# Graph network blocks: attention, gated relational, GAT and basis convolutions

A Trainium2 kernel in raw Bass, and a series of changes to it. Each change is traced through the code, then its result is given.

The kernel passes 96 nodes of 512 features through four graph blocks on one core, with a separate program per engine and counting semaphores as the only order between them. In the second block the Sync engine streams basis tiles into eight `ring` slots. Over two rounds of four tiles the Tensor engine multiplies them into `bank[0]` and `bank[1]`, the Scalar engine copies the products out, and the Tensor engine contracts them into `bank[2]`. During the second of its two layers the GPSIMD engine also prepares edge chunks in two slots of `src_c` and `work`, which the Tensor engine sums into `bank[6]` and `bank[7]`. The GAT block then projects the nodes in halves, with bias rows spread over the nodes by `pick` products and kept in `bvec`, while the Vector and Scalar engines form the softmax and the Tensor engine applies its weights.

## The inputs

The reference program's inputs, by name, type and shape:

~~~text
x: float32 [96, 512]
src: int32 [1536]
dst: int32 [1536]
edge_type_2: int32 [1536]
edge_type_8: int32 [1536]
edge_weight: float32 [1536]
L0_gnn_Wq: float32 [512, 512]
L0_gnn_Wk: float32 [512, 512]
L0_gnn_Wv: float32 [512, 512]
L0_gnn_bq: float32 [512]
L0_gnn_bk: float32 [512]
L0_gnn_bv: float32 [512]
L1_gnn_basis1: float32 [30, 512, 512]
L1_gnn_att1: float32 [2, 30]
L1_gnn_gate_w1: float32 [2, 512, 1]
L1_gnn_root1: float32 [512, 512]
L1_gnn_bias1: float32 [512]
L1_gnn_basis2: float32 [30, 512, 512]
L1_gnn_att2: float32 [2, 30]
L1_gnn_gate_w2: float32 [2, 512, 1]
L1_gnn_root2: float32 [512, 512]
L1_gnn_bias2: float32 [512]
L2_gnn_W1: float32 [512, 1024]
L2_gnn_a_src1: float32 [4, 256]
L2_gnn_a_dst1: float32 [4, 256]
L2_gnn_b1: float32 [1024]
L2_gnn_W2: float32 [1024, 1024]
L2_gnn_a_src2: float32 [4, 256]
L2_gnn_a_dst2: float32 [4, 256]
L2_gnn_b2: float32 [1024]
L2_gnn_Wfc: float32 [1024, 512]
L2_gnn_bfc: float32 [512]
L3_gnn_basis0: float32 [4, 512, 512]
L3_gnn_comp0: float32 [8, 4]
L3_gnn_bias0: float32 [512]
L3_gnn_loop0: float32 [512, 512]
L3_gnn_basis1: float32 [4, 512, 512]
L3_gnn_comp1: float32 [8, 4]
L3_gnn_bias1: float32 [512]
L3_gnn_loop1: float32 [512, 512]
~~~

## The kernel

This version passes the check below. Parts that the changes do not touch are left out, as marked.

~~~python
from contextlib import ExitStack
import concourse.bass as bass
from concourse import mybir
F32 = mybir.dt.float32
BF16 = mybir.dt.bfloat16
I32 = mybir.dt.int32
ALU = mybir.AluOpType
ACT = mybir.ActivationFunctionType
X = mybir.AxisListType.X
N = 96
D = 512
E = 1536
P = 128
EC = E // P
KC = D // P
HEADS, HD = 8, 64
NB, NR = 30, 2
BLOCKS = 4
BP = NB * BLOCKS
GROUPS, STEPS = 4, 4
TILE = BLOCKS * GROUPS * STEPS
TILES = D // TILE
HALVES = 2
SLOTS = 8
LOOP_TILES = SLOTS // HALVES
GH, GC = 4, 256
GD = GH * GC
ET, EB = 8, 4
EPS = 1e-5
ABSENT = -1e30
ROW_BV, ROW_L1B, ROW_B1, ROW_B2, ROW_BFC, ROW_L3B = 0, 1, 3, 5, 7, 8
ROWS = 10
def gnn_blocks(nc, io, out):
    with ExitStack() as ctx:
        def sb(name, shape, dt=F32):
            return ctx.enter_context(nc.sbuf_tensor(name, shape, dt))
        def sem(name):
            return ctx.enter_context(nc.semaphore(name))
# ... lines 39 to 85 left out
        is_type = sb("is_type", [P, EC, ET])
        typed = sb("typed", [P, EC, EB, ET])
        coef = sb("coef", [P, EC, 2, EB])
        work = sb("work", [P, 2, 2 * EB * N])
        score = work[0:N, 0, 0:GH * N].rearrange("p (g s) -> p g s", g=GH)
# ... lines 91 to 93 left out
        expand = work[0:2 * NR, 1, GH * N + GC:GH * N + GC + BP].rearrange("p (b k) -> p b k", b=NB)
        avec_rows = work[0:LOOP_TILES].rearrange("p a f -> p (a f)")[:, 2 * N:16 * N].rearrange(
            "p (i f) -> p i f", i=2)[:, :, 0:D]
        al = sb("al", [N, 2, GH])
# ... lines 98 to 100 left out
        bank = [ctx.enter_context(nc.psum_tensor(f"bank{i}", [P, D], F32)) for i in range(8)]
# ... lines 102 to 104 left out
        conv_w = [[ring[:, slot, c * 4 * D:(c + 1) * 4 * D].rearrange("p (k f) -> p k f", k=KC) for slot, c in at]
                  for at in (((4, 0), (4, 1), (5, 0), (5, 1), (6, 0)), ((7, 0), (7, 1), (0, 0), (0, 1), (6, 1)))]
        names = """x_in edges_in rel_in wqk_in wv_in bias_in bqk_in rows_in avec_in gate_in att_in etype_in weight_in comp_in
            root1_in root2_in w1_in w1b_in w2_in w2b_in wfc_in b0a_in b0b_in loops_in b1a_in b1b_in out_done
            ident_ready iota_ready consts_ready edges_float hots_ready hot0_ready
# ... lines 110 to 117 left out
            avec_done avec_ready
            bvec_done bvec_ready proj_done src_dots dst_dots diag_ready e_done softmax_step s_masked s_exp
            gat_h_ready alpha_ready alpha_sum gat_rcp alpha_turned alphaT_ready
            gat_out gat_low_ready gat_h2_ready gat_h3_ready
# ... lines 122 to 125 left out
        def row(ap):
            return ap.rearrange("(a f) -> a f", a=1)
        def chunked(w):
            return w.rearrange("(k p) f -> p k f", p=P)
        BN, MEAN, VAR, VAR_EPS, RSTD, NEG_MAX, EXP_SUM, EXP_RCP, NEG_HALF = 0, 6, 7, 10, 11, 8, 9, 12, 16
        GAT_MAX, GAT_SUM, GAT_RCP = 20, 24, 28
        def pick(r, of=ROWS):
            return ident[0:of, r:r + 1].broadcast_to([of, N])
        def rstd_pow(pool, n):
            pool.wait_ge(s["consts_ready"], 1)
            pool.wait_ge(s["ln_var"], n)
            nc.gpsimd.tensor_tensor(stat[:, RSTD:RSTD + 1], stat[:, VAR_EPS:VAR_EPS + 1],
                                    stat[:, NEG_HALF:NEG_HALF + 1], ALU.pow).then_inc(s["ln_rstd"], 1)
        def copy_low(act, g):
            act.wait_ge(s["low_done"], g + 1)
            nc.scalar.copy(hT[:, 0:4, :], bank[3][:, 0:4 * N].rearrange("p (k n) -> p k n", k=4)
                           ).then_inc(s["low_ready"], 1)
        def evacuate(engine, head):
            to = gat_o[:, head * GC:(head + 1) * GC]
            ps = (bank[4], bank[4], bank[4], bank[5])[head][0:N, head % 2 * GC:(head % 2 + 1) * GC]
            scale = stat[:, GAT_RCP + head:GAT_RCP + head + 1]
            if engine is nc.scalar:
                return engine.activation(to, ps, ACT.Relu, scale=scale)
            return engine.tensor_scalar(to, ps, scale, 0.0, ALU.mult, ALU.max)
        def edge_coefficients(dve):
            dve.wait_ge(s["etype_in"], 16)
# ... lines 152 to 154 left out
            dve.wait_ge(s["coef_steps"], 1)
            nc.vector.tensor_tensor(is_type[:], edge_f[:, 3, :].unsqueeze(2).broadcast_to([P, EC, ET]),
                                    iota[:, 0:ET].unsqueeze(1).broadcast_to([P, EC, ET]), ALU.is_equal
                                    ).then_inc(s["coef_steps"], 1)
            dve.wait_ge(s["coef_steps"], 2)
            for layer in range(2):
                nc.vector.tensor_tensor(
                    typed[:], is_type[:].unsqueeze(2).broadcast_to([P, EC, EB, ET]),
                    comp[:, layer, :].rearrange("p (t b) -> p b t", t=ET).unsqueeze(1).broadcast_to([P, EC, EB, ET]),
                    ALU.mult).then_inc(s["coef_steps"], 1)
                dve.wait_ge(s["coef_steps"], 3 + 2 * layer)
                nc.vector.tensor_reduce(coef[:, :, layer, :], typed[:], X, ALU.add).then_inc(s["coef_steps"], 1)
                dve.wait_ge(s["coef_steps"], 4 + 2 * layer)
            both = coef[:].rearrange("p e l b -> p e (l b)")
            nc.vector.tensor_tensor(both, both, weight[:].unsqueeze(2).broadcast_to([P, EC, 2 * EB]), ALU.mult
                                    ).then_inc(s["coef_ready"], 1)
        def gat_softmax(dve, g, half):
# ... lines 172 to 174 left out
            def step(ins, k):
                ins.then_inc(s["softmax_step"], 1)
                dve.wait_ge(s["softmax_step"], 4 * (n - 1) + k)
            def per_head(ap):
                return ap.unsqueeze(2).broadcast_to([N, 2, N])
            def every_head(ap):
                return ap.unsqueeze(1).broadcast_to([N, 2, N])
            def dots(side, done):
                for head in (2 * half, 2 * half + 1):
                    nc.vector.tensor_tensor_reduce(
                        out=dot_out[head % 2], in0=gat_bank(g, half)[0:N, head % 2 * GC:(head % 2 + 1) * GC],
                        in1=avec[:, 2 * g + side, head * GC:(head + 1) * GC], scale=1.0, scalar=0.0,
                        op0=ALU.mult, op1=ALU.add, accum_out=al[:, side, head:head + 1]).then_inc(s[done], 1)
            def sum_up(m):
                pair = slice(2 * ((m - 1) % 2), 2 * ((m - 1) % 2) + 2)
                cols = slice(pair.start, pair.stop)
                dve.wait_ge(s["alpha_ready"], m)
                nc.vector.tensor_reduce(stat[:, GAT_SUM + cols.start:GAT_SUM + cols.stop], score2[:, pair, :], X, ALU.add
                                        ).then_inc(s["alpha_sum"], 1)
                dve.wait_ge(s["alpha_sum"], m)
                nc.vector.reciprocal(stat[:, GAT_RCP + cols.start:GAT_RCP + cols.stop],
                                     stat[:, GAT_SUM + cols.start:GAT_SUM + cols.stop]).then_inc(s["gat_rcp"], 1)
            dve.wait_ge(s["avec_ready"], 8)
            dve.wait_ge(s["bvec_ready"], 4)
            dve.wait_ge(s["proj_done"], n)
            if n > 1:
# ... lines 201 to 217 left out
            cols = slice(half * D, (half + 1) * D)
            nc.vector.tensor_tensor(gat_h[:, cols], gat_bank(g, half)[0:N, :], bvec[:, g, cols], ALU.add
                                    ).then_inc(s["gat_h_ready"], 1)
            dve.wait_ge(s["s_exp"], n)
# ... lines 222 to 224 left out
        def gat_bank(g, half):
            return bank[((0, 1), (7, 2))[g][half]]
        def basis_product(pe, layer, it, u, half):
            slot = HALVES * u + half
            pe.wait_ge(half_in[slot], it * 16 + (layer * TILES // LOOP_TILES + 1) * 16)
            for step in range(STEPS // HALVES):
                q = half * (STEPS // HALVES) + step
                for j in range(GROUPS):
                    c = (j * (STEPS // HALVES) + step) * D
                    mm = nc.tensor.matmul(bank[u % 2][32 * j:32 * j + 32, :],
                                          att_w[:, layer, q * 32:(q + 1) * 32], ring[0:BP, slot, c:c + D],
                                          start=(q == 0), stop=(q == STEPS - 1))
            mm.then_inc(s["half_free"], 1)
        def contract(pe, layer, it, u):
            mm_tile = it * LOOP_TILES + (layer * TILES + u + 1)
            pe.wait_ge(s["w_copied"], mm_tile)
            pe.wait_ge(s["y_ready"], mm_tile)
            nc.tensor.matmul(bank[2][0:N, :], y_now[:, u, :], w_sb[:, u % 2, :], start=False, stop=True,
                             skip_group_check=True).then_inc(s["contracted"], 1)
        def open_edge_mixes(pe):
            pe.wait_ge(s["yT_ready"], 2)
            for n in range(2):
                nc.tensor.matmul(bank[6 + n][0:N, 0:EB * N], ident[0:1, 1:N + 1],
                                 ones[0:1, :].unsqueeze(1).broadcast_to([1, EB, N]), start=True, stop=True,
                                 skip_group_check=True)
        def edge_mix(pe, c, b):
            pe.wait_ge(s["hot_c_ready"], c + 1)
            pe.wait_ge(s["hot_w_ready"], c + 1)
            for n in range(2):
                mm = nc.tensor.matmul(bank[6 + n][0:N, 0:EB * N], src_c[:, b, :],
                                      work[:, b, n * EB * N:(n + 1) * EB * N], start=False, stop=True,
                                      skip_group_check=True)
            mm.then_inc(s["hot_w_used"], 1)
        def gat_vector(pe, it, u):
            nc.tensor.matmul(bank[3 + u % 2][0:N, :],
                             pick(u, LOOP_TILES), avec_rows[:, bass.ds(it, 1), :], start=True, stop=True).then_inc(s["avec_done"], 1)
        def bias_bank(g):
            return bank[(4, 3, 4, 5)[g]]
        def gat_biases(pe, gs):
            for g in gs:
                if g >= 2:
                    pe.wait_ge(s["bvec_ready"], g - 1)
                nc.tensor.matmul(bias_bank(g)[0:N, :], pick(ROW_B1 + g), rows[:], start=True, stop=True
                                 ).then_inc(s["bvec_done"], 1)
        def biases_out(act, gs):
            for g in gs:
                act.wait_ge(s["bvec_done"], g + 1)
                nc.scalar.copy(bvec[:, g // 2, (g % 2) * D:(g % 2 + 1) * D], bias_bank(g)[0:N, :]
                               ).then_inc(s["bvec_ready"], 1)
        def late_loads(sp):
            sp.dma_start(edge_i[:, 3, :], io["edge_type_8"].rearrange("(p c) -> p c", p=P)).then_inc(s["etype_in"], 16)
            sp.dma_start(weight[:], io["edge_weight"].rearrange("(p c) -> p c", p=P)).then_inc(s["weight_in"], 16)
            for layer in range(2):
                sp.dma_start(comp[:, layer, :], io[f"L3_gnn_comp{layer}"].rearrange("t b -> (t b)").partition_broadcast(P)
                              ).then_inc(s["comp_in"], 16)
            single = ((ROW_BFC, "L2_gnn_bfc"), (ROW_L3B, "L3_gnn_bias0"), (ROW_L3B + 1, "L3_gnn_bias1"))
            double = ((ROW_B1, io["L2_gnn_b1"]), (ROW_B2, io["L2_gnn_b2"]))
            for r, name in single:
                sp.dma_start(rows[r:r + 1, :], row(io[name])).then_inc(s["rows_in"], 16)
            for r, ap in double:
                sp.dma_start(rows[r:r + 2, :], ap.rearrange("(a f) -> a f", a=2)).then_inc(s["rows_in"], 16)
            sp.dma_start(root2, chunked(io["L1_gnn_root2"])).then_inc(s["root2_in"], 16)
        @block.sync
        def _(sp):
            sp.dma_start(x[:], io["x"]).then_inc(s["x_in"], 16)
            for n, w in enumerate((io["L0_gnn_Wq"], io["L0_gnn_Wk"])):
                sp.dma_start(wqk[:, n, :, :], chunked(w)[:, :, D - HD:D]).then_inc(s["wqk_in"], 16)
            for n, name in enumerate(("bq", "bk")):
                sp.dma_start(bqk[:, n, :], row(io[f"L0_gnn_{name}"])[:, D - HD:D]).then_inc(s["bqk_in"], 16)
            sp.dma_start(rows[ROW_BV:ROW_BV + 1, :], row(io["L0_gnn_bv"])).then_inc(s["bias_in"], 16)
            sp.dma_start(wv, chunked(io["L0_gnn_Wv"])).then_inc(s["wv_in"], 16)
            for r in range(2):
                sp.dma_start(rows[ROW_L1B + r:ROW_L1B + r + 1, :], row(io[f"L1_gnn_bias{r + 1}"])).then_inc(s["bias_in"], 16)
            sp.dma_start(root1, chunked(io["L1_gnn_root1"])).then_inc(s["root1_in"], 16)
            for layer, basis in enumerate((io["L1_gnn_basis1"], io["L1_gnn_basis2"])):
                if layer:
                    late_loads(sp)
                view = basis.rearrange("b (t k j h q) o -> t h b k j (q o)", t=TILES, k=BLOCKS, j=GROUPS, h=HALVES)
                with sp.Fori(0, TILES // LOOP_TILES) as it:
                    for slot in range(SLOTS):
                        sp.wait_ge(s["half_free"], it * SLOTS + (layer * TILES * HALVES + slot + 1))
                        tile = view[bass.ds(it * LOOP_TILES + slot // HALVES, 1), slot % HALVES]
                        sp.dma_start(ring[0:BP, slot, :].rearrange("p (j f) -> p j f", j=GROUPS),
                                     tile.rearrange("t b k j f -> (t b) k j f")).then_inc(half_in[slot], 16)
            def slot_free(slot):
                sp.wait_ge(s["half_free"], 2 * TILES * HALVES + slot + 1)
# ... lines 311 to 320 left out
            def bases(to, basis, b):
                return sp.dma_start(to, basis[b:b + 2].rearrange("b (k p) f -> p (b k) f", p=P))
            slot_free(4)
            bases(ring[:, 4, :].rearrange("p (c f) -> p c f", c=8), io["L3_gnn_basis0"], 0).then_inc(s["b0a_in"], 16)
# ... lines 325 to 337 left out
        def _(pool):
            nc.gpsimd.memset(stat[0:1, 13:14], 0.0).then_inc(s["half_free"], SLOTS)
            nc.gpsimd.memset(stat[0:1, 14:15], 0.0).then_inc(s["contracted"], LOOP_TILES)
            nc.gpsimd.memset(stat[0:1, 15:16], 0.0).then_inc(s["hot_w_used"], 2)
            nc.gpsimd.iota(iota[:], [[1, N]], base=0, channel_multiplier=0,
                           allow_small_or_imprecise_dtypes=True).then_inc(s["iota_ready"], 1)
            nc.gpsimd.memset(ident[:], 0.0).then_inc(s["ident_ready"], 1)
            pool.wait_ge(s["ident_ready"], 1)
# ... lines 346 to 354 left out
            pool.wait_ge(s["avec_done"], 8)
            with pool.Fori(0, EC // 2) as it:
                for b in range(2):
                    pool.wait_ge(s["hot_w_used"], it * 2 + (b + 1))
                    nc.gpsimd.tensor_copy(src_c[:, b:b + 1, :], src_hot[:, bass.ds(it * 2 + b, 1), :]
                                          ).then_inc(s["hot_c_ready"], 1)
                    nc.gpsimd.tensor_tensor(
                        work[:, b, :].rearrange("p (c n) -> p c n", n=N),
                        dst_hot[:, bass.ds(it * 2 + b, 1), :].broadcast_to([P, 2 * EB, N]),
                        coef[:, bass.ds(it * 2 + b, 1), :, :].rearrange("p e l b -> p (e l b)").unsqueeze(2)
                        .broadcast_to([P, 2 * EB, N]),
                        ALU.mult).then_inc(s["hot_w_ready"], 1)
# ... lines 367 to 369 left out
        def _(act):
            for n, name in enumerate(("src", "dst")):
                act.dma_start(edge_i[:, n, :], io[name].rearrange("(p c) -> p c", p=P)).then_inc(s["edges_in"], 16)
            act.dma_start(edge_i[:, 2, :], io["edge_type_2"].rearrange("(p c) -> p c", p=P)).then_inc(s["rel_in"], 16)
            for layer in range(2):
                act.dma_start(att_rows[layer * NR:(layer + 1) * NR, :], io[f"L1_gnn_att{layer + 1}"]
                              ).then_inc(s["att_in"], 16)
                act.dma_start(gate_rows[layer * NR:(layer + 1) * NR, :],
                              io[f"L1_gnn_gate_w{layer + 1}"].rearrange("r f a -> r (f a)")).then_inc(s["gate_in"], 16)
            for n, name in enumerate(("a_src1", "a_dst1", "a_src2", "a_dst2")):
                act.dma_start(avec_rows[n % 2 * 2:n % 2 * 2 + 2, n // 2, :],
                              io[f"L2_gnn_{name}"].rearrange("g c -> (g c)").rearrange("(a f) -> a f", a=2)
                              ).then_inc(s["avec_in"], 16)
            act.wait_ge(s["qk_done"], 1)
            nc.scalar.copy(qk, bank[5][0:HD, 0:2 * N].rearrange("p (a n) -> p a n", a=2)).then_inc(s["qk_ready"], 1)
            act.wait_ge(s["v_done"], 1)
            nc.scalar.copy(v, bank[6][0:N, :]).then_inc(s["v_ready"], 1)
            act.wait_ge(s["max_ready"], 1)
            nc.scalar.activation(score[:, 1, :], score[:, 0, :], ACT.Exp, bias=stat[:, NEG_MAX:NEG_MAX + 1],
                                 accum_out=stat[:, EXP_SUM:EXP_SUM + 1]).then_inc(s["exp_ready"], 1)
            for layer in range(2):
                act.wait_ge(s["gates_done"], layer + 1)
                nc.scalar.activation(z_exp[:], bank[4][0:N, 0:NR], ACT.Exp, scale=-1.0).then_inc(s["z_ready"], 1)
                act.wait_ge(s["yT_done"], 2 * layer + 1)
                if layer:
                    act.wait_ge(s["y_ready"], TILES)
                nc.scalar.copy(yT[:, 0:4, :], bank[5][:, 0:4 * N].rearrange("p (t n) -> p t n", t=4)
                               ).then_inc(s["yT_a"], 1)
                if layer:
                    biases_out(act, range(0, 2))
                with act.Fori(0, TILES // LOOP_TILES) as it:
                    for u in range(LOOP_TILES):
                        act.wait_ge(s["half_free"], it * SLOTS + (SLOTS + HALVES * (layer * TILES + u + 1)))
                        nc.scalar.copy(w_sb[:, u % 2, :], bank[u % 2][:]).then_inc(s["w_copied"], 1)
                        if layer == 0:
                            act.wait_ge(s["avec_done"], it * LOOP_TILES + (u + 1))
                            nc.scalar.copy(early[0:N, :].rearrange("p (g f) -> p g f", g=8)
                                           [:, bass.ds(it * LOOP_TILES + u, 1), :],
                                           bank[3 + u % 2][0:N, :].unsqueeze(1)).then_inc(s["avec_ready"], 1)
            biases_out(act, range(2, 4))
            for g in range(2):
                for half in range(2):
                    n = 2 * g + half + 1
                    heads = slice(2 * half, 2 * half + 2)
                    act.wait_ge(s["s_masked"], n)
                    nc.scalar.activation(score2[:, heads, :], score[:, heads, :], ACT.Exp).then_inc(s["s_exp"], 1)
                    if half:
                        copy_low(act, g)
                    act.wait_ge(s["alpha_turned"], n)
                    nc.scalar.copy(alphaT[:, heads, :],
                                   bank[6][0:N, 2 * half * N:(2 * half + 2) * N].rearrange("p (g n) -> p g n", g=2)
                                   ).then_inc(s["alphaT_ready"], 1)
                    act.wait_ge(s["gat_rcp"], n)
                    if half == 0:
                        act.wait_ge(s["gat_out"], 3 * g + 1)
                        for head in (0, 1):
                            evacuate(nc.scalar, head).then_inc(s["gat_low_ready"], 1)
                    else:
                        act.wait_ge(s["gat_out"], 3 * g + 3)
                        evacuate(nc.scalar, 3).then_inc(s["gat_h3_ready"], 1)
            for layer in range(2):
                for k in (1, 3):
                    act.wait_ge(s["zT_done"], layer * KC + k + 1)
                    nc.scalar.copy(zT[:, k, :], bank[3 + k][:, 0:5 * N]).then_inc(s["zT_act"], 1)
        @block.vector
        def _(dve):
            def layer_norm(n):
                nc.vector.bn_stats(stat[:, BN:BN + 6], x[:]).then_inc(s["ln_stats"], 1)
                dve.wait_ge(s["ln_stats"], 2 * n - 1)
                nc.vector.bn_aggr(stat[:, MEAN:MEAN + 2], stat[:, BN:BN + 6]).then_inc(s["ln_stats"], 1)
                dve.wait_ge(s["ln_stats"], 2 * n)
                nc.vector.tensor_scalar(stat[:, VAR_EPS:VAR_EPS + 1], stat[:, VAR:VAR + 1], EPS, None, ALU.add
                                        ).then_inc(s["ln_var"], 1)
                nc.vector.tensor_scalar(h[:], x[:], stat[:, MEAN:MEAN + 1], 0.0, ALU.subtract, ALU.max
                                        ).then_inc(s["ln_centred"], 1)
                dve.wait_ge(s["ln_centred"], n)
                dve.wait_ge(s["ln_rstd"], n)
                nc.vector.tensor_scalar(h[:], h[:], stat[:, RSTD:RSTD + 1], None, ALU.mult).then_inc(s["h_ready"], 1)
            def copy_hT(n):
                dve.wait_ge(s["hT_done"], n)
                nc.vector.tensor_copy(hT[:, 0:4, :], bank[3][:, 0:4 * N].rearrange("p (k n) -> p k n", k=4)
                                      ).then_inc(s["hT_ready"], 1)
# ... lines 452 to 459 left out
            dve.wait_ge(s["iota_ready"], 1)
            every_node = iota[:].unsqueeze(1).broadcast_to([P, EC, N])
            for n, hot in enumerate((src_hot, dst_hot)):
                nc.vector.tensor_tensor(hot, edge_f[:, n, :].unsqueeze(2).broadcast_to([P, EC, N]), every_node,
                                        ALU.is_equal).then_inc(s["hots_ready"], 1)
            dve.wait_ge(s["edges_float"], 3)
            dve.wait_ge(s["hots_ready"], 2)
            nc.vector.tensor_tensor(src_hot0, src_hot, is_rel0[:].unsqueeze(2).broadcast_to([P, EC, N]),
                                    ALU.mult).then_inc(s["hot0_ready"], 1)
            dve.wait_ge(s["ident_ready"], 2)
# ... lines 470 to 491 left out
            dve.wait_ge(s["masked"], 1)
            nc.vector.tensor_reduce(stat[:, NEG_MAX:NEG_MAX + 1], score[:, 0, :], X, ALU.max, negate=True
                                    ).then_inc(s["max_ready"], 1)
            dve.wait_ge(s["exp_ready"], 1)
# ... lines 496 to 519 left out
            for layer in range(2):
# ... lines 521 to 538 left out
                dve.wait_ge(s["yT_ready"], layer + 1)
                with dve.Fori(0, TILES // LOOP_TILES) as it:
                    for u in range(LOOP_TILES):
                        dve.wait_ge(s["contracted"], it * LOOP_TILES + (layer * TILES + u + 1))
                        nc.vector.tensor_copy(y_now[:, u:u + 1, :], yT[:, bass.ds(it * LOOP_TILES + u, 1), :]
                                              ).then_inc(s["y_ready"], 1)
                dve.wait_ge(s["contracted"], LOOP_TILES + (layer + 1) * TILES)
                if layer == 0:
                    nc.vector.tensor_scalar(h[:], bank[2][0:N, :], 0.0, None, ALU.max).then_inc(s["h_ready"], 1)
# ... lines 548 to 551 left out
            for g in range(2):
                if g == 0:
                    copy_hT(4)
                    for n in range(2):
                        dve.wait_ge(s["hot_w_used"], 2 + EC)
                        nc.vector.tensor_copy(mix3[:, n, 0:EB * N], bank[6 + n][0:N, 0:EB * N]).then_inc(s["mix_ready"], 1)
                        nc.vector.tensor_copy(mix3[:, n, EB * N:], ident[0:N, 0:N]).then_inc(s["mix_ready"], 1)
# ... lines 559 to 580 left out
        def _(pe):
            def transposes(source, n, to, done):
                for k in range(4):
                    c = (n + k) * P
                    mm = nc.tensor.transpose(to[:, k * N:(k + 1) * N], source[:, c:c + P], ident[0:N, 0:N])
                mm.then_inc(s[done], 1)
# ... lines 587 to 593 left out
            for n in range(2):
                q_ps = bank[5][0:HD, n * N:(n + 1) * N]
                nc.tensor.matmul(q_ps, bqk[:, n, :], ones[0:1, :], start=True, stop=False)
                for k in range(KC):
                    mm = nc.tensor.matmul(q_ps, wqk[:, n, k, :], hT[:, k, :], start=False, stop=(k == KC - 1))
# ... lines 599 to 601 left out
            for n, (left, right) in enumerate(((src_hot, dst_hot), (dst_hot, src_hot), (dst_hot, src_hot0))):
                for c in range(EC):
                    mm = nc.tensor.matmul(bank[4][0:N, n * N:(n + 1) * N], left[:, c, :], right[:, c, :],
                                          start=(c == 0), stop=(c == EC - 1))
            mm.then_inc(s["counts_done"], 1)
            pe.wait_ge(s["qk_ready"], 1)
            nc.tensor.matmul(bank[7][0:N, 0:N], qk[:, 0, :], qk[:, 1, :], start=True, stop=True).then_inc(s["scores_done"], 1)
            pe.wait_ge(s["bias_in"], 48)
            nc.tensor.matmul(bank[6][0:N, :], ones[0:1, :], rows[0:1, :], start=True, stop=False)
            pe.wait_ge(s["wv_in"], 16)
            for k in range(KC):
# ... lines 613 to 625 left out
            pe.wait_ge(s["att_turned_ready"], 1)
            nc.tensor.matmul(bank[5][0:N, 0:D - HD], uniform[:], v[:, 0:D - HD], start=True, stop=True)
            nc.tensor.matmul(bank[5][0:N, D - HD:D], alphaT[:, 0, :], v[:, D - HD:D], start=True, stop=True
                             ).then_inc(s["attn_done"], 1)
            for layer in range(2):
# ... lines 631 to 636 left out
                    mm = nc.tensor.matmul(bank[4][0:N, 0:NR], hT[:, k, :], gateT[:, k, layer * NR:(layer + 1) * NR],
                                          start=(k == 0), stop=(k == KC - 1))
                mm.then_inc(s["gates_done"], 1)
                pe.wait_ge(s["bias_in"], 48)
                nc.tensor.matmul(bank[2][0:N, :], pick(ROW_L1B + layer, ROW_B1), rows[0:ROW_B1, :], start=True, stop=True,
                                 skip_group_check=True)
                pe.wait_ge(s[f"root{layer + 1}_in"], 16)
                root = (root1, root2)[layer]
                for k in range(KC):
                    nc.tensor.matmul(bank[2][0:N, :], hT[:, k, :], root[:, k, :], start=False, stop=True,
                                     skip_group_check=True)
                pe.wait_ge(s["mixed_ready"], 2 * (layer + 1))
                pe.wait_ge(s["rel_ready"], 2)
                for t in range(TILES):
                    y_ps = bank[5 + t // 4][:, (t % 4) * N:(t % 4 + 1) * N]
                    for r in range(NR):
                        mm = nc.tensor.matmul(y_ps, mixed[:, r, t * P:(t + 1) * P], relT[:, r, :],
                                              start=(r == 0), stop=(r == NR - 1))
                    if t % 4 == 3:
                        mm.then_inc(s["yT_done"], 1)
                pe.wait_ge(s["attw_ready"], 4)
                if layer == 0:
                    pe.wait_ge(s["avec_in"], 64)
                else:
                    pe.wait_ge(s["rows_in"], 16 * 5)
                    gat_biases(pe, range(0, 2))
                    open_edge_mixes(pe)
                rounds = TILES // LOOP_TILES
                mixes = ((0,), (1, 2), (3,), (4,))
                with pe.Fori(0, rounds) as it:
                    for u in range(LOOP_TILES):
                        basis_product(pe, layer, it, u, 0)
                        if u:
                            contract(pe, layer, it, u - 1)
                        if layer == 0:
                            gat_vector(pe, it, u)
                        else:
                            for n in mixes[u]:
                                edge_mix(pe, it * (EC // rounds) + n, n % 2)
                        basis_product(pe, layer, it, u, 1)
                    contract(pe, layer, it, LOOP_TILES - 1)
                    if layer:
                        edge_mix(pe, it * (EC // rounds) + EC // rounds - 1, 1)
                if layer == 0:
                    pe.wait_ge(s["avec_ready"], 8)
            def proj(g, half, ks, first, last):
                W = (W1, W2)[g]
                for k in ks:
                    mm = nc.tensor.matmul(gat_bank(g, half)[0:N, :], hT[:, k, :], W[:, k, half * D:(half + 1) * D],
                                          start=(k == first), stop=(k == last))
                if ks[-1] == last:
                    mm.then_inc(s["proj_done"], 1)
            def fc(ks):
                for k in ks:
                    mm = nc.tensor.matmul(bank[0][0:N, :], hT[:, k, :], Wfc[:, k, :], start=False, stop=(k == 7))
                if ks[-1] == 7:
                    mm.then_inc(s["fc_done"], 1)
            def source_scores(g, half):
                n = 2 * g + half + 1
                pe.wait_ge(s["diag_ready"], n)
                nc.tensor.matmul(bank[5][0:N, 2 * half * N:(2 * half + 2) * N], ones[:],
                                 score[:, 2 * half:2 * half + 2, :].rearrange("p g n -> p (g n)"),
                                 start=True, stop=True).then_inc(s["e_done"], 1)
            def turn_weights(g, half):
                pe.wait_ge(s["alpha_ready"], 2 * g + half + 1)
                for head in (2 * half, 2 * half + 1):
                    mm = nc.tensor.transpose(bank[6][0:N, head * N:(head + 1) * N], score2[:, head, :], ident[0:N, 0:N])
                mm.then_inc(s["alpha_turned"], 1)
            def weigh(g, half):
                pe.wait_ge(s["alphaT_ready"], 2 * g + half + 1)
                pe.wait_ge(s["gat_h_ready"], 2 * g + half + 1)
                if half:
                    pe.wait_ge(s["gat_low_ready"], 2 * (g + 1))
                for head in (2 * half, 2 * half + 1):
                    ps = (bank[4], bank[4], bank[4], bank[5])[head]
                    mm = nc.tensor.matmul(ps[0:N, head % 2 * GC:(head % 2 + 1) * GC], alphaT[:, head, :],
                                          gat_h[:, head * GC:(head + 1) * GC], start=True, stop=True)
                    if head:
                        mm.then_inc(s["gat_out"], 1)
            gat_biases(pe, range(2, 4))
            pe.wait_ge(s["h_ready"], 4)
            transposes(h, 0, bank[3], "hT_done")
            pe.wait_ge(s["hT_ready"], 4)
            pe.wait_ge(s["w1_in"], 16)
            proj(0, 0, range(0, 4), 0, 3)
            pe.wait_ge(s["w1b_in"], 16)
            proj(0, 1, range(0, 2), 0, 3)
            pe.wait_ge(s["bvec_ready"], 4)
            source_scores(0, 0)
            proj(0, 1, range(2, 4), 0, 3)
            for g in range(2):
                turn_weights(g, 0)
                source_scores(g, 1)
                weigh(g, 0)
                pe.wait_ge(s["gat_low_ready"], 2 * (g + 1))
                transposes(gat_o, 0, bank[3], "low_done")
                if g:
                    nc.tensor.matmul(bank[0][0:N, :], pick(ROW_BFC), rows[:], start=True, stop=False)
                turn_weights(g, 1)
                pe.wait_ge(s["low_ready"], g + 1)
                if g == 0:
                    pe.wait_ge(s["w2_in"], 16)
                    pe.wait_ge(s["mix_ready"], 4)
                    proj(1, 0, range(0, 1), 0, 7)
                else:
                    pe.wait_ge(s["wfc_in"], 16)
                    fc(range(0, 1))
                weigh(g, 1)
                if g == 0:
                    proj(1, 0, range(1, 4), 0, 7)
                else:
                    fc(range(1, 4))
# ... lines 749 to 760 left out
            for layer in range(2):
                ps = (bank[7], bank[2])[layer]
                nc.tensor.matmul(ps[0:N, :], pick(ROW_L3B + layer), rows[:], start=True, stop=False)
                pe.wait_ge(s["h_ready"], 5 + layer)
                pe.wait_ge(s["mix_ready"], 4)
                for k in range(KC):
                    nc.tensor.matmul(bank[3 + k][:, 0:5 * N], h[:, k * P:(k + 1) * P], mix3[:, layer, :],
                                     start=True, stop=True).then_inc(s["zT_done"], 1)
                for name in (("b0a_in", "b0b_in"), ("b1a_in", "b1b_in"))[layer]:
                    pe.wait_ge(s[name], 16)
# ... lines 771 to 777 left out
_OUTS = [((N, D), "float32")]
def kernel(**inputs):
# ... lines 780 to 785 left out
    for name in inputs:
        a = _np.ascontiguousarray(inputs[name])
        arrays[f"in_{name}_dram"] = a
        io[name] = nc.dram_tensor(f"in_{name}_dram", a.shape, _mybir.dt.from_np(a.dtype), kind="ExternalInput").ap()
    shape, dtype = _OUTS[0]
    result = nc.dram_tensor("out_0_dram", shape, _mybir.dt.from_np(_np.dtype(dtype)), kind="ExternalOutput").ap()
    gnn_blocks(nc, io, result)
    r = _run(nc, [arrays], core_ids=[0])
    return r.results[0]["out_0_dram"]
~~~

## The check

Each version is built for the chip and then run in the instruction-level simulator with its race detector on. The run must end, and the outputs must be finite and agree with the reference within bounds. A version can fail by a data race (a PSUM bank conflict among them), a semaphore race, a deadlock, NaN or inf, wrong values, a read of memory that it has not written, or a refusal by the build. The simulator fills memory that was never written with NaN and refuses most reads of bytes that still belong to an earlier tile.

## Change 1, to the kernel above

~~~diff
--- before.py
+++ after.py
@@ -721,7 +721,6 @@
             proj(0, 0, range(0, 4), 0, 3)
             pe.wait_ge(s["w1b_in"], 16)
             proj(0, 1, range(0, 2), 0, 3)
-            pe.wait_ge(s["bvec_ready"], 4)
             source_scores(0, 0)
             proj(0, 1, range(2, 4), 0, 3)
             for g in range(2):
~~~

The change removes the Tensor engine's wait for `bvec_ready` to reach 4 that stood between the first part of `proj(0, 1, ...)` and `source_scores(0, 0)`. Two things are to be checked: whether the write of `bank[5]` in `source_scores` stays ordered after the scalar copy of the last bias out of `bank[5]`, and whether `weigh` writes `bank[4]` only after the bias there has been copied to `bvec`.

In `gat_biases(pe, range(2, 4))` the product for `g` of 3 fills `bank[5]`, and its Scalar copy gives the fourth increment of `bvec_ready`. `source_scores(0, 0)` overwrites columns 0 to 191 of that bank. Its remaining wait is `diag_ready` at 1, the only wait in the function that can cover its operand `score`. Those scores rest on the dot products of `dots`, which is local to `gat_softmax`, so every call of it follows the printed `dve.wait_ge(s["bvec_ready"], 4)`. The signal that lets the product start already lies behind all four copies, and `bank[5]` has been read.

`bank[4]` holds the bias for `g` of 2, copied out as the third increment. `weigh(0, 0)` writes heads 0 and 1 there after waiting for `gat_h_ready` at 1. That count is raised by the Vector add of `bvec[:, g, cols]`, which stands below the same wait for 4. The bias has left `bank[4]` before the product writes it. Removing a wait holds no engine longer, and both banks stay ordered.

Verdict: it passes the check.

Result: the version passed the check.

## Change 2, on top of change 1

This one passes the check and is taken as given; a later change starts from it.

~~~diff
--- before.py
+++ after.py
@@ -258,19 +258,13 @@
         def gat_vector(pe, it, u):
             nc.tensor.matmul(bank[3 + u % 2][0:N, :],
                              pick(u, LOOP_TILES), avec_rows[:, bass.ds(it, 1), :], start=True, stop=True).then_inc(s["avec_done"], 1)
-        def bias_bank(g):
-            return bank[(4, 3, 4, 5)[g]]
-        def gat_biases(pe, gs):
-            for g in gs:
+        def gat_biases(pe):
+            pe.wait_ge(s["rows_in"], 16 * 5)
+            for g in range(4):
                 if g >= 2:
                     pe.wait_ge(s["bvec_ready"], g - 1)
-                nc.tensor.matmul(bias_bank(g)[0:N, :], pick(ROW_B1 + g), rows[:], start=True, stop=True
+                nc.tensor.matmul(bank[3 + g % 2][0:N, :], pick(ROW_B1 + g), rows[:], start=True, stop=True
                                  ).then_inc(s["bvec_done"], 1)
-        def biases_out(act, gs):
-            for g in gs:
-                act.wait_ge(s["bvec_done"], g + 1)
-                nc.scalar.copy(bvec[:, g // 2, (g % 2) * D:(g % 2 + 1) * D], bias_bank(g)[0:N, :]
-                               ).then_inc(s["bvec_ready"], 1)
         def late_loads(sp):
             sp.dma_start(edge_i[:, 3, :], io["edge_type_8"].rearrange("(p c) -> p c", p=P)).then_inc(s["etype_in"], 16)
             sp.dma_start(weight[:], io["edge_weight"].rearrange("(p c) -> p c", p=P)).then_inc(s["weight_in"], 16)
@@ -396,7 +390,10 @@
                 nc.scalar.copy(yT[:, 0:4, :], bank[5][:, 0:4 * N].rearrange("p (t n) -> p t n", t=4)
                                ).then_inc(s["yT_a"], 1)
                 if layer:
-                    biases_out(act, range(0, 2))
+                    for g in range(4):
+                        act.wait_ge(s["bvec_done"], g + 1)
+                        nc.scalar.copy(bvec[:, g // 2, (g % 2) * D:(g % 2 + 1) * D], bank[3 + g % 2][0:N, :]
+                                       ).then_inc(s["bvec_ready"], 1)
                 with act.Fori(0, TILES // LOOP_TILES) as it:
                     for u in range(LOOP_TILES):
                         act.wait_ge(s["half_free"], it * SLOTS + (SLOTS + HALVES * (layer * TILES + u + 1)))
@@ -406,7 +403,6 @@
                             nc.scalar.copy(early[0:N, :].rearrange("p (g f) -> p g f", g=8)
                                            [:, bass.ds(it * LOOP_TILES + u, 1), :],
                                            bank[3 + u % 2][0:N, :].unsqueeze(1)).then_inc(s["avec_ready"], 1)
-            biases_out(act, range(2, 4))
             for g in range(2):
                 for half in range(2):
                     n = 2 * g + half + 1
@@ -658,11 +654,9 @@
                 if layer == 0:
                     pe.wait_ge(s["avec_in"], 64)
                 else:
-                    pe.wait_ge(s["rows_in"], 16 * 5)
-                    gat_biases(pe, range(0, 2))
+                    gat_biases(pe)
                     open_edge_mixes(pe)
                 rounds = TILES // LOOP_TILES
-                mixes = ((0,), (1, 2), (3,), (4,))
                 with pe.Fori(0, rounds) as it:
                     for u in range(LOOP_TILES):
                         basis_product(pe, layer, it, u, 0)
@@ -671,12 +665,10 @@
                         if layer == 0:
                             gat_vector(pe, it, u)
                         else:
-                            for n in mixes[u]:
+                            for n in range(EC // rounds * u // LOOP_TILES, EC // rounds * (u + 1) // LOOP_TILES):
                                 edge_mix(pe, it * (EC // rounds) + n, n % 2)
                         basis_product(pe, layer, it, u, 1)
                     contract(pe, layer, it, LOOP_TILES - 1)
-                    if layer:
-                        edge_mix(pe, it * (EC // rounds) + EC // rounds - 1, 1)
                 if layer == 0:
                     pe.wait_ge(s["avec_ready"], 8)
             def proj(g, half, ks, first, last):
@@ -713,7 +705,6 @@
                                           gat_h[:, head * GC:(head + 1) * GC], start=True, stop=True)
                     if head:
                         mm.then_inc(s["gat_out"], 1)
-            gat_biases(pe, range(2, 4))
             pe.wait_ge(s["h_ready"], 4)
             transposes(h, 0, bank[3], "hT_done")
             pe.wait_ge(s["hT_ready"], 4)
~~~

## Change 3, to the kernel above

~~~diff
--- before.py
+++ after.py
@@ -258,18 +258,16 @@
         def gat_vector(pe, it, u):
             nc.tensor.matmul(bank[3 + u % 2][0:N, :],
                              pick(u, LOOP_TILES), avec_rows[:, bass.ds(it, 1), :], start=True, stop=True).then_inc(s["avec_done"], 1)
-        def bias_bank(g):
-            return bank[(4, 3, 4, 5)[g]]
         def gat_biases(pe, gs):
             for g in gs:
                 if g >= 2:
                     pe.wait_ge(s["bvec_ready"], g - 1)
-                nc.tensor.matmul(bias_bank(g)[0:N, :], pick(ROW_B1 + g), rows[:], start=True, stop=True
+                nc.tensor.matmul(bank[4 + g % 2][0:N, :], pick(ROW_B1 + g), rows[:], start=True, stop=True
                                  ).then_inc(s["bvec_done"], 1)
         def biases_out(act, gs):
             for g in gs:
                 act.wait_ge(s["bvec_done"], g + 1)
-                nc.scalar.copy(bvec[:, g // 2, (g % 2) * D:(g % 2 + 1) * D], bias_bank(g)[0:N, :]
+                nc.scalar.copy(bvec[:, g // 2, (g % 2) * D:(g % 2 + 1) * D], bank[4 + g % 2][0:N, :]
                                ).then_inc(s["bvec_ready"], 1)
         def late_loads(sp):
             sp.dma_start(edge_i[:, 3, :], io["edge_type_8"].rearrange("(p c) -> p c", p=P)).then_inc(s["etype_in"], 16)
~~~

The change drops `bias_bank` and has the four bias products and their copies alternate between `bank[4]` and `bank[5]`. Two things are to be checked: whether the product for `g` of 3 writes `bank[5]` only after the bias of `g` of 1 has been copied out, and whether the product for `g` of 1 writes `bank[5]` only after the scalar copy into `yT` has read it.

The product for `g` of 1 now fills `bank[5]`, and its copy gives the second increment of `bvec_ready`. The product for `g` of 3 fills the same bank after `pe.wait_ge(s["bvec_ready"], g - 1)`, a wait for 2. The earlier bias has been copied out by then, so this place holds.

In the second layer, tiles `t` of 0 to 3 end in `bank[5][:, 0:4 * N]`. The Scalar engine copies them to `yT` after `yT_done` reaches 3 and `y_ready` reaches 8. The Tensor engine meanwhile goes on to `bank[6]`, then passes `attw_ready` at 4, which the first layer already required, and `rows_in` at 80, which five row loads raise. Neither depends on that copy. The wait for `yT_ready` sits in `open_edge_mixes`, after `gat_biases(pe, range(0, 2))`.

The product for `g` of 1 can therefore write partitions 0 to 95 of `bank[5]` before or during the copy. The Trainium skill's PSUM page forbids two engines in one bank and quadrant at once, and an earlier write also replaces the values meant for `yT`.

Verdict: it fails with a data race.

Result: the version failed with a data race.

~~~text
PsumBankConflict: PSUM bank conflict (core 0): Activation READ(bank5) and the earlier PE WRITE(bank5) both use PSUM bank 5, partitions 0-31, and nothing orders them: the earlier instruction is PE instruction #268 and engine Activation is only synchronized with PE instructions through #258. Two engines may not access one 2048-byte PSUM bank within the same 32-partition quadrant at the same time, reads included and whether or not their bytes overlap (here partitions 0-95 on PE and 0-127 on Activation): the bank is one single-ported RAM per partition and the hardware does not arbitrate. On trn2 the NEFF runs to completion and NRT reports TRAINIUM_NC_ERROR_TYPE_PSUM_COLLISION (NRT_EXEC_COMPLETED_WITH_ERR, code 1004), a colliding read can return corrupted data and a colliding Activation or DVE write is mostly dropped; measured for every pairing of a PE write, an Activation read or write and a DVE read or write in one block, clean across quadrants and across banks. Order the two with a semaphore wait, or put them on different banks. (neuron-cc's scheduler fences such pairs, in a pass concourse does not run; Tile serializes the accesses to each PSUM bank.)
[cut]
~~~

## Change 4, on top of change 2

~~~diff
--- before.py
+++ after.py
@@ -712,6 +712,7 @@
             proj(0, 0, range(0, 4), 0, 3)
             pe.wait_ge(s["w1b_in"], 16)
             proj(0, 1, range(0, 2), 0, 3)
+            pe.wait_ge(s["bvec_ready"], 4)
             source_scores(0, 0)
             proj(0, 1, range(2, 4), 0, 3)
             for g in range(2):
~~~

The change adds a Tensor engine wait for `bvec_ready` to reach 4 between the first part of `proj(0, 1, ...)` and `source_scores(0, 0)`. Two things are to be checked: whether the four increments of `bvec_ready` can all happen without Tensor engine work issued after this wait, and whether `source_scores` writes `bank[5]` only after the scalar copy of `bank[5]` into `yT` has finished.

The four Scalar copies that raise `bvec_ready` stand under `if layer:`, ahead of the second layer's loop, and each adds 1. They wait for `bvec_done` at 1 to 4, raised by the four products of `gat_biases(pe)`, which the Tensor engine issues before `with pe.Fori(0, rounds) as it:`. Inside that function `g` of 2 waits for `bvec_ready` at 1 and `g` of 3 for 2, counts that need no product after the first two. All Tensor engine work behind the count of 4 comes earlier in that engine's program than the new wait, so the wait is always met.

Tiles 0 to 3 of the second layer end in `bank[5]`, and the Scalar copy into `yT` comes before the four bias copies in that engine's program. The Trainium skill's PSUM page states that the ScalarE queue is strict FIFO, so the fourth bias copy completes behind the `yT` copy. Seeing 4, the Tensor engine knows `bank[5]` has been read. The biases use `bank[3]` and `bank[4]` only, so `source_scores` overwrites nothing that is still needed.

Verdict: it passes the check.

Result: the version passed the check.
